# A change to a kernel

A Trainium2 kernel in Tile for eight cores. Each change is traced through the code before it is run; then its result is given, and at the end why.

## The inputs

From the reference program:

~~~python
kernel_name = 'mk_prb_d2_jaxref_r8_e7b4b1'
~~~

The reference program's inputs, by name, type and shape, before any split over the cores:

~~~text
L0_attn_x: bfloat16 [4, 1024, 128]
L0_attn_ln1_w: bfloat16 [128]
L0_attn_ln1_b: bfloat16 [128]
L0_attn_Wqk: bfloat16 [32, 128]
L0_attn_bqk: bfloat16 [32]
L0_attn_Wv: bfloat16 [256, 128]
L0_attn_bv: bfloat16 [256]
L0_attn_Wg: bfloat16 [256, 128]
L0_attn_bg: bfloat16 [256]
L0_attn_Wo: bfloat16 [128, 256]
L0_attn_bo: bfloat16 [128]
L0_attn_ln2_w: bfloat16 [128]
L0_attn_ln2_b: bfloat16 [128]
L0_attn_gamma: bfloat16 [4, 32]
L0_attn_beta: bfloat16 [4, 32]
L0_attn_pos_emb: bfloat16 [65]
L0_ffn_centroids: bfloat16 [64, 128]
L0_ffn_expert_biases: bfloat16 [64]
L0_ffn_Ws_up: bfloat16 [128, 64]
L0_ffn_Ws_down: bfloat16 [64, 128]
L0_ffn_W_up: bfloat16 [64, 128, 64]
L0_ffn_W_down: bfloat16 [64, 64, 128]
L1_attn_Wv: bfloat16 [128, 128]
L1_attn_bv: bfloat16 [128]
L1_attn_Wo: bfloat16 [128, 128]
L1_attn_bo: bfloat16 [128]
L1_ffn_gate_w: bfloat16 [8, 128]
L1_ffn_gate_b: bfloat16 [8]
L1_ffn_w0: bfloat16 [8, 256, 128]
L1_ffn_b0: bfloat16 [8, 256]
L1_ffn_w1: bfloat16 [8, 256, 128]
L1_ffn_b1: bfloat16 [8, 256]
L1_ffn_w2: bfloat16 [8, 128, 256]
L1_ffn_b2: bfloat16 [8, 128]
~~~

## The kernel

This version passes the check below. Parts that the changes do not touch are left out, as marked.

~~~python
from contextlib import ExitStack
import numpy as np
import ml_dtypes
from concourse import mybir, bass
from concourse.libnrt import PhysicalAddress, get_dma_mask_from_physical, logical_to_physical_core_id
BF = mybir.dt.bfloat16
HF = mybir.dt.float16
F32 = mybir.dt.float32
ACT = mybir.ActivationFunctionType
ALU = mybir.AluOpType
AX = mybir.AxisListType
EPS = 1e-5
SAFE = 60.0 * 8.0 ** 0.5
SHRINK = 2.0 ** -40
GROUP = [list(range(8))]
def input_shard_spec():
    return {
        "L0_attn_x": (("core_a", "core_b"), "hbm", None),
        "L0_ffn_W_up": (("core_a", "core_b", "hbm"), None, None),
        "L0_ffn_W_down": (("core_a", "core_b", "hbm"), None, None),
        "L1_ffn_w0": (("core_a", "core_b", "hbm"), None, None),
        "L1_ffn_w1": (("core_a", "core_b", "hbm"), None, None),
        "L1_ffn_w2": (("core_a", "core_b", "hbm"), None, None),
        "L1_attn_Wv": ("hbm", None),
        "L1_attn_bv": ("hbm",),
    }
def _consts():
    c = np.zeros((128, 128 * 3 + 127), np.float32)
    c[:, 0:128] = np.eye(128)
    for m in range(128):
        h, d = divmod(m, 32)
        c[h * 32 + (d + 16) % 32, 128 + m] = 1.0
    for m in range(128):
        c[32 * (m // 32) + 8, 256 + m] = 1.0
    for m in range(127):
        c[min(abs(m - 63), 32), 384 + m] = 1.0
    return c.astype(ml_dtypes.bfloat16)
# ... lines 38 to 51 left out
def _peer(arm, rank):
    base = arm.logical - arm.logical % 8
    phys = logical_to_physical_core_id(base + rank, arm.node_id_4, trn_type="TRN2")
    return phys, PhysicalAddress.from_phys(phys), get_dma_mask_from_physical(arm.pa.phys, phys)
def kernel(tc, ins, outs):
    nc = tc.nc
    V, S, T, P = nc.vector, nc.scalar, nc.tensor, nc.gpsimd
    sp = nc.sync
# ... lines 60 to 63 left out
    EN = mybir.EngineType
    with tc.sbuf_pool(name="per", bufs=1) as per, tc.psum_pool(name="ps", bufs=2) as ps, ExitStack() as stp, ExitStack() as st0, ExitStack() as st1, ExitStack() as st2:
        l0 = st0.enter_context(tc.sbuf_pool(name="l0", bufs=1))
        pools = {"wk": l0, "sb": l0, "px": stp.enter_context(tc.psum_pool(name="px0", bufs=2))}
        def big(name, shape=(128, 2, 512), dt=F32):
            return pools["px"].tile(list(shape), dt, name=name, tag="big", bufs=2)
        def unit(name, shape=(128, 512), dt=F32):
            return pools["px"].tile(list(shape), dt, name=name, tag="unit", bufs=2)
        def tq32(name):
            return pools["px"].tile([128, 512], F32, name=name, tag="tq", bufs=2)
        def tp32(name):
            return ps.tile([128, 512], F32, name=name, tag="tp", bufs=2)
        def tpbf(name, shape, dt=BF):
            return ps.tile(shape, dt, name=name, tag="tp", bufs=2)
        def acc(name, shape=(128, 512)):
            return ps.tile(list(shape), F32, name=name, tag="acc", bufs=2)
        def keep(name, shape, dt=BF, bufs=1):
            return per.tile(list(shape), dt, name=name, bufs=bufs)
        def sb(name, shape, dt=BF):
            return pools["sb"].tile(list(shape), dt, name=name)
        def wkt(shape, dt, name, bufs=2):
            return pools["wk"].tile(list(shape), dt, name=name, bufs=bufs)
        def after(inst, earlier):
            tc.add_manual_dep(inst.ins, earlier.ins.name, mybir.DependencyInfo(mybir.DependencyClass.NoSync, mybir.DependencyReason.DATA), reason="order")
# ... lines 88 to 90 left out
        xall = keep("xall", [128, 2, 512])
# ... lines 92 to 97 left out
        sp.dma_start(out=x_sb[:].rearrange("p (s u) d -> p s u d", s=2), in_=ins["L0_attn_x"][0, :, :].rearrange("(s p u) d -> p s u d", s=2, u=2))
# ... lines 99 to 101 left out
        sp.dma_start(out=wupm[:], in_=ins["L0_ffn_W_up"][:, :, :].rearrange("e d f -> d e f"))
# ... lines 103 to 106 left out
        sp.dma_start(out=cst[:], in_=cst_d[:, :])
# ... lines 108 to 117 left out
        sp.dma_start(out=wqkn[:], in_=ins["L0_attn_Wqk"][:, :])
        wvn = sb("wvn", [128, 2, 128])
        sp.dma_start(out=wvn[:], in_=ins["L0_attn_Wv"][:, :].rearrange("(c p) d -> p c d", c=2))
        wgn = sb("wgn", [128, 2, 128])
        sp.dma_start(out=wgn[:], in_=ins["L0_attn_Wg"][:, :].rearrange("(c p) d -> p c d", c=2))
        pe_col = sb("pe_col", [33, 1])
        sp.dma_start(out=pe_col[:], in_=ins["L0_attn_pos_emb"][0:33].unsqueeze(1))
        rows = keep("rows", [128, 736])
        P.memset(rows[:].bitcast(mybir.dt.uint32), 0)
        sp.dma_start(out=rows[0:1, 32:288], in_=ins["L0_attn_bv"][:].unsqueeze(0))
        sp.dma_start(out=wdnm[:], in_=ins["L0_ffn_W_down"][:, :, :].rearrange("e f d -> (e f) d").rearrange("(k p) d -> p k d", p=128))
        rope = sb("rope", [128, 2, 512], HF)
        pid = sp.partition_id()
        sp.dma_start(out=rope[:], in_=rope_d[bass.ds((pid % 2) * 128, 128), :].rearrange("p (a n) -> p a n", a=2))
        wsu = sb("wsu", [128, 64])
        sp.dma_start(out=wsu[:], in_=ins["L0_ffn_Ws_up"][:, :])
        wsd = sb("wsd", [64, 128])
        sp.dma_start(out=wsd[:], in_=ins["L0_ffn_Ws_down"][:, :])
        won = sb("won", [128, 256])
        sp.dma_start(out=won[:], in_=ins["L0_attn_Wo"][:, :])
        sp.dma_start(out=rows[0:1, 608:736], in_=ins["L0_attn_ln2_b"][:].unsqueeze(0))
        wn = sb("wn", [128, 6, 128])
        ln2w = sb("ln2w", [128, 128])
        ld = {}
        sp.dma_start(out=wn[:, 2:4, :], in_=ins["L1_ffn_w1"][0, :, :].rearrange("(c p) d -> p c d", c=2))
        sp.dma_start(out=wn[:, 0:2, :], in_=ins["L1_ffn_w0"][0, :, :].rearrange("(c p) d -> p c d", c=2))
        sp.dma_start(out=wn[:, 4:6, :], in_=ins["L1_ffn_w2"][0, :, :].rearrange("d (c p) -> d c p", c=2))
        sp.dma_start(out=ln2w[:], in_=ins["L0_attn_ln2_w"][:].unsqueeze(0).to_broadcast([128, 128]))
        sp.dma_start(out=rows[0:1, 288:416], in_=ins["L0_attn_bo"][:].unsqueeze(0))
# ... lines 147 to 176 left out
        cc = st2.enter_context(tc.collective(replica_groups=GROUP, shared_outs=[kvr[:], xall[:], ev[:], wup[:], wdn[:]] + [w[:] for w in wl1], sems=8))
        def swap_send(dst, src, sem):
            for arm in tc.SwitchCoreId([EN.Pool], n=512):
                _, pa, m = _peer(arm, (arm.logical % 8) ^ 1)
                cc.remote_dma(dst, src, remote_sem=cc.sems[sem], pid=pa.pnc, routing_id=pa.rid, dma_engine_mask=m)
        def swap_wait(dst, sem):
            for arm in tc.SwitchCoreId([EN.Pool], n=512):
                _, pa, m = _peer(arm, (arm.logical % 8) ^ 1)
                cc.wait_inc(cc.sems[sem], bin(m).count("1"), acquire=[dst])
        def spread(dst, src, sem):
            return cc.remote_dma_broadcast_einops(dst, src, remote_sem=cc.sems[sem], repeat="R p f -> S p R f")
        def transp(dst, src):
            T.transpose(dst, src, (idh[:] if src.dtype == HF else ident)[0:src.shape[0], 0:src.shape[0]])
        def ln_stats(src3, name, n=4):
            st = keep("st_" + name, [128, n, 6], F32)
            mv = keep("mv_" + name, [128, n, 2], F32)
            for t in range(n):
                V.bn_stats(st[:, t, :], src3[:, t, :])
            for t in range(n):
                V.bn_aggr(mv[:, t, :], st[:, t, :])
            return mv
        def rstd_of(mv, name, n=4):
            ve = keep("ve_" + name, [128, n], F32)
            V.tensor_scalar(ve[:], mv[:, :, 1], 1.0, EPS, ALU.mult, ALU.add)
            rs = keep("rs_" + name, [128, n], F32)
            P.tensor_tensor(rs[:], ve[:], mhalf[:, 0:n], ALU.pow)
            return rs
# ... lines 204 to 211 left out
        V.tensor_copy(idf[:], ident)
        idh = keep("idh", [128, 128], HF)
        V.tensor_copy(idh[:], ident)
        def warm(n):
            dm = unit("dm")
            for _ in range(n):
                T.matmul(dm[:], warmt[:, 0:128], warmt[:], start=True, stop=True)
# ... lines 219 to 225 left out
        xnT32 = sb("xnT32", [128, 512], F32)
        xnT = sb("xnT", [128, 512], HF)
        pts = [acc("pt_xn0"), acc("pt_xn1")]
        for t in range(4):
# ... lines 230 to 235 left out
        V.tensor_copy(sel[:], ident[:, 0:32].unsqueeze(2).to_broadcast([128, 32, 64]))
        xh = sb("xh", [128, 4, 128], HF)
        for t in range(4):
            P.tensor_scalar(xh[:, t, :], x_sb[:, t, :], mv0[:, t, 0:1], rs0b[:, t:t + 1], ALU.subtract, ALU.mult)
            if t == 1:
                cc.wait_inc(cc.sems[3], n_up, acquire=[wup[:]])
        n_dn = spread(wdn[:].rearrange("p (r e) f -> p r (e f)", r=8), wdnm[:].rearrange("p e f -> p (e f)"), 4)
        warm(3)
        affs = [acc("aff%d" % h, (128, 2, 64)) for h in H2]
        for t in range(4):
            T.matmul(affs[t // 2][:, t % 2, :], xnT32[:, 128 * t:128 * t + 128], centT[:], start=True, stop=True)
        yffs, hss, hws, st = {}, {}, {}, {}
        cwb = {}
        cw_d = [nc.dram_tensor("cw_d%d" % h, [64, 256], HF) for h in H2]
        def shared_up(h):
            psh = tp32("psh")
            T.matmul(psh[0:64, 0:256], wsu[:], xnT[:, 256 * h:256 * h + 256], start=True, stop=True)
            st["psh"] = psh
        def shared_act(h):
            st["hsh"] = wkt([64, 256], HF, "hsh")
            S.activation(st["hsh"][:], st["psh"][0:64, 0:256], ACT.Silu)
        def shared_down(h):
            hsh = st["hsh"]
            yffs[h] = acc("yff%d" % h, (128, 2, 128))
            for t in range(2):
                T.matmul(yffs[h][:, t, :], ident, x_sb[:, 2 * h + t, :], start=(t == 0), stop=False, skip_group_check=True)
                T.matmul(yffs[h][:, t, :], ones[:, 0:128], rows[:, 608:736], start=False, stop=False, skip_group_check=True)
                T.matmul(yffs[h][:, t, :], hsh[:, 128 * t:128 * t + 128], wsd[:], start=False, stop=False, skip_group_check=True)
        pus = {}
        def U(k, n=2):
            for i in ((0, 1) if n == 2 else (n,)):
                h, q = divmod(k, 8)
                pus[k, i] = unit("pu", (128, 2, 256))
                for j in H2:
                    kk = 4 * q + 2 * i + j
                    T.matmul(pus[k, i][:, j, :], wup[:, 2 * kk:2 * kk + 2, :].rearrange("p a b -> p (a b)"), xnT[:, 256 * h:256 * h + 256], start=True, stop=True)
        def H(k, n=2):
            for i in ((0, 1) if n == 2 else (n,)):
                if i == 0:
                    hss[k] = wkt([128, 4, 256], HF, "hs", bufs=11)
                S.activation(hss[k][:, 2 * i:2 * i + 2, :].rearrange("p a b -> p (a b)"), pus[k, i][:].rearrange("p a b -> p (a b)"), ACT.Silu)
        def UH(k):
            for i in H2:
                U(k, i)
                H(k, i)
        pcs = {}
        def PC(k):
            h, q = divmod(k, 8)
            for i in H2:
                pc = tq32("pc")
                for j in H2:
                    kk = 4 * q + 2 * i + j
                    T.matmul(pc[:, 256 * j:256 * j + 256], sel[:, 2 * kk:2 * kk + 2, :].rearrange("p a b -> p (a b)"), cwT[h][:], start=True, stop=True)
                pcs[k, i] = pc
        def M(k):
            hws[k] = hss[k]
            for i in H2:
                V.tensor_tensor(hws[k][:, 2 * i:2 * i + 2, :], hss[k][:, 2 * i:2 * i + 2, :], pcs[k, i][:].rearrange("p (a b) -> p a b", a=2), ALU.mult)
        def mul(k, eng):
            h, q = divmod(k, 8)
            hws[k] = hss[k]
            eng.tensor_tensor(hws[k][:], hss[k][:], cwb[h, q // 4][:, 4 * (q % 4):4 * (q % 4) + 4, :], ALU.mult)
        def down(k):
            h, q = divmod(k, 8)
            for j in range(4):
                kk = 4 * q + j
                for t in range(2):
                    T.matmul(yffs[h][:, t, :], hws[k][:, j, 128 * t:128 * t + 128], wdn[:, kk, :], start=False, stop=(kk == 31), skip_group_check=True)
        def r2(shape, dt, name):
            return [wkt(shape, dt, name) for h in H2]
        biased, th, top8, repl = r2([128, 2, 64], F32, "biased"), r2([128, 2, 64], F32, "th"), r2([128, 2, 8], F32, "top8"), r2([128, 2, 64], F32, "repl")
        msk, wsel, wsum, wrec = r2([128, 2, 64], F32, "msk"), r2([128, 2, 64], F32, "wsel"), r2([128, 2], F32, "wsum"), r2([128, 2], F32, "wrec")
        cw, cwT = r2([128, 2, 64], HF, "cw"), r2([128, 256], HF, "cwT")
        for h in H2:
            P.memset(cwT[h][64:128, :], 0.0)
        vcol = sb("vcol", [128, 7], F32)
        wqkT = sb("wqkT", [128, 4, 32])
        x1T = sb("x1T", [128, 512], HF)
        wvgT = sb("wvgT", [128, 4, 128])
        wvT, wgT = wvgT[:, 0:2, :], wvgT[:, 2:4, :]
        vr = sb("vr", [1, 127])
        toe = nc.dram_tensor("toe", [64, 127], BF)
# ... lines 318 to 325 left out
        H(1, 0)
        pxh = tpbf("pt_xh", [128, 512], HF)
        for t in range(4):
            transp(pxh[:, 128 * t:128 * t + 128], xh[:, t, :])
# ... lines 330 to 369 left out
        pcw = ps.tile([64, 512], HF, name="pt_cw", tag="acc", bufs=2)
# ... lines 371 to 377 left out
        sp.dma_start(out=toe[:, :].unsqueeze(0), in_=vr[:].unsqueeze(1).to_broadcast([1, 64, 127]))
        def cw_load(h, q):
            cwb[h, q] = wkt([128, 16, 256], HF, "cwb", bufs=3)
            for a in H2:
                src = cw_d[h][:, :].rearrange("(k a) n -> a k n", a=2)[a:a + 1, 16 * q:16 * q + 16, :].to_broadcast([64, 16, 256])
                sp.dma_start(out=cwb[h, q][64 * a:64 * a + 64, :, :], in_=src)
# ... lines 384 to 389 left out
        b2n, bvb, gb1 = ld["b2n"], ld["bvb"], ld["gb1"]
        hh = sb("hh", [128, 512], HF)
        vtok = sb("vtok", [128, 4, 256], HF)
        r1 = sb("r1", [128, 512], HF)
        r2_ = sb("r2_", [128, 512], HF)
        ra = sb("ra", [64, 512], HF)
        rb = sb("rb", [64, 512], HF)
        gate = sb("gate", [128, 2, 512], HF)
        def PV(i):
            pv = unit("pv", (128, 2, 256))
            for b in H2:
                T.matmul(pv[:, b, :], x1T[:, 256 * i + 128 * b:256 * i + 128 * b + 128], wvT.rearrange("p a b -> p (a b)"), start=True, stop=False)
                T.matmul(pv[:, b, :], ones[:, 0:128], rows[:, 32:288], start=False, stop=True)
            S.activation(vtok[:, 2 * i:2 * i + 2, :].rearrange("p a b -> p (a b)"), pv[:].rearrange("p a b -> p (a b)"), ACT.Silu)
        def g_hh():
            V.tensor_scalar(hh[:], qk[:], vcol[:, 2:3], vcol[:, 3:4], ALU.mult, ALU.add)
            phs = tp32("phs")
            T.matmul(phs[:], perm, hh[:], start=True, stop=True)
            P.tensor_tensor(r1[:], hh[:], rope[:, 0, :], ALU.mult)
            st["phs"] = phs
        def g_rope():
            V.tensor_tensor(r2_[:], st["phs"][:], rope[:, 1, :], ALU.mult)
            V.tensor_tensor(ra[:], r1[0:64, :], r2_[0:64, :], ALU.add)
            V.tensor_tensor(rb[:], r1[64:128, :], r2_[64:128, :], ALU.add)
        def g_gate(c):
            pg = unit("pg")
            T.matmul(pg[:], wgT[:, c, :], x1T[:], start=True, stop=True)
            S.activation(gate[:, c, :], pg[:], ACT.Silu, bias=vcol[:, 4 + c:5 + c])
        def g_quad():
            psq = tp32("psq")
            T.matmul(psq[:], ident, btab[:].unsqueeze(1).to_broadcast([128, 4, 128]), start=True, stop=False, skip_group_check=True)
            for b in range(4):
                T.matmul(psq[:, 128 * b:128 * b + 128], rb[0:32, 128 * b:128 * b + 128], ra[0:32, 128 * b:128 * b + 128], start=False, stop=True, skip_group_check=True)
            pt = tpbf("pt_lk", [128, 4, 32], HF)
            for b in range(4):
                T.transpose(pt[:, b, :], rb[32:64, 128 * b:128 * b + 128], idh[32:64, 32:64], tile_position=(32, 0))
            st["psq"], st["plk"] = psq, pt
        lktok = sb("lktok", [128, 4, 32], HF)
        att = sb("att", [128, 4, 128], F32)
        att2 = sb("att2", [128, 4, 128], HF)
        def g_quad_act():
            S.mul(lktok[:], st["plk"][:], 1.0 / 16.0)
            S.activation(att[:], st["psq"][:].rearrange("p (a b) -> p a b", a=4), ACT.Relu)
        def g_att2():
            V.tensor_tensor(att2[:], st["psq"][:].rearrange("p (a b) -> p a b", a=4), att[:], ALU.mult)
        def g_kv():
            pkv = tp32("pkv")
            for b in range(4):
                T.matmul(pkv[32:64, 0:256], lktok[:, b, :], vtok[:, b, :], start=(b == 0), stop=(b == 3), tile_position=(0, 32))
            st["pkv"] = pkv
        def g_kvx():
            S.copy(kvx[32:64, :], st["pkv"][32:64, 0:256])
            swap_send(kvr[:], kvx[:], 0)
        def g_wo():
            pw = tpbf("pwo", [128, 2, 128])
            for c in H2:
                transp(pw[:, c, :], won[:, 128 * c:128 * c + 128])
            woT = sb("woT", [128, 2, 128])
            S.copy(woT[:], pw[:])
            st["woT"] = woT
        kvs = sb("kvs", [64, 256], HF)
        og = sb("og", [128, 2, 512], HF)
        def g_out(c):
            if c == 0:
                V.tensor_tensor(kvs[32:64, :], kvx[32:64, :], kvr[32:64, :], ALU.add)
            po = tp32("po")
            for b in range(4):
                T.matmul(po[:, 128 * b:128 * b + 128], vtok[:, b, 128 * c:128 * c + 128], att2[:, b, :], start=(b == 0), stop=False, skip_group_check=True)
            T.matmul(po[:], kvs[32:64, 128 * c:128 * c + 128], ra[32:64, :], start=False, stop=True, skip_group_check=True, tile_position=(32, 0))
            V.tensor_tensor(og[:, c, :], po[:], gate[:, c, :], ALU.mult)
        ylw = sb("ylw", [128, 4, 128], F32)
        def g_proj_a():
            woT = st["woT"]
            pyt = tp32("py")
            py = pyt[:].rearrange("p (t d) -> p t d", t=4)
            for t in range(4):
                for c in range(2):
                    T.matmul(py[:, t, :], og[:, c, 256 * (t // 2):256 * (t // 2) + 256].rearrange("e (p u) -> e u p", u=2)[:, t % 2, :], woT[:, c, :], start=(c == 0), stop=False)
                T.matmul(py[:, t, :], ones[:, 0:128], rows[:, 288:416], start=False, stop=True)
            mvy = ln_stats(py, "y")
            st["rsy"] = rstd_of(mvy, "y")
            for t in range(4):
                V.scalar_tensor_tensor(ylw[:, t, :], py[:, t, :], mvy[:, t, 0:1], ln2w[:], ALU.subtract, ALU.mult)
        x1 = keep("x1", [128, 4, 128], F32)
        xb32 = keep("xb32", [128, 4, 128], F32)
        xbT = keep("xbT", [128, 512])
        xbT32 = keep("xbT32", [128, 512], F32)
        gbc = [keep("gbc%d" % h, [128, 8, 256]) for h in H2]
        wgT8 = keep("wgT8", [8, 512])
        wg_d = [nc.dram_tensor("wg_d%d" % h, [8, 256], BF) for h in H2]
        bcol = keep("bcol", [128, 32], F32)
        gwT = keep("gwT", [128, 8], F32)
        wvT1 = keep("wvT1", [128, 64])
        wvp = keep("wvp", [128, 8, 32])
        bvp = keep("bvp", [1, 8, 32])
        bvc = keep("bvc", [128, 2], F32)
        wop = keep("wop", [128, 16, 4, 32])
        woT1 = keep("woT1", [128, 16, 128])
        vaug = keep("vaug", [128, 8, 8, 32])
        wm = [sb("wm%d" % k, [128, 2, 128]) for k in range(3)]
        n_w = {}
        def w_prep(k):
            pw = tpbf("pwl", [128, 2, 128])
            for j in H2:
                transp(pw[:, j, :], wn[:, 2 * k + j, :])
            S.copy(wm[k][:], pw[:])
            n_w[k] = spread(wl1[k][:].rearrange("p e j h -> p e (j h)"), wm[k][:].rearrange("p j h -> p (j h)"), 5 + k)
        def w_wait(k):
            cc.wait_inc(cc.sems[5 + k], n_w[k], acquire=[wl1[k][:]])
        def l1_small_pe():
            st['pw2'] = pw = tpbf("pw2", [128, 8, 128])
            transp(pw[:, 0, 0:32], ld["b01n"][:])
            transp(pw[:, 1, 0:8], ld["gwn"][:])
            transp(pw[:, 2, 0:64], ld["wv1n"][:])
        def l1_small(ld):
            pw = st['pw2']
            V.tensor_copy(bcol[:], pw[:, 0, 0:32])
            V.tensor_copy(gwT[:], pw[:, 1, 0:8])
            V.tensor_copy(wvT1[:], pw[:, 2, 0:64])
        def l1_pool(ld):
            P.memset(bvp[:], 0.0)
            P.tensor_copy(bvp[:, :, 0:8], rows[0:1, 416:480].rearrange("p (h j) -> p h j", j=8))
            P.memset(wvp[:], 0.0)
            P.tensor_copy(wvp[:, :, 0:8], wvT1[:].rearrange("p (h j) -> p h j", j=8))
            P.memset(vaug[:].rearrange("p a b c -> p (a b c)").bitcast(mybir.dt.uint32), 0)
            P.memset(vaug[:, :, :, 8:9], 1.0)
        def l1_pool2(ld):
            P.memset(wop[:].rearrange("p a b c -> p (a b c)").bitcast(mybir.dt.uint32), 0)
            P.tensor_copy(wop[:, :, :, 0:8], ld["wo1n"][:].rearrange("p (q j) -> p q j", j=8).unsqueeze(2).to_broadcast([128, 16, 4, 8]))
        def l1_bias():
            pbv = tp32("pbv")
            for s in H2:
                T.matmul(pbv[:, s:s + 1], bvp[:, 4 * s:4 * s + 4, :].rearrange("p a b -> p (a b)"), ones[0:1, 0:1], start=True, stop=True)
            V.tensor_copy(bvc[:], pbv[:, 0:2])
        def wo_prep(hlf):
            pw = tpbf("pw3", [128, 8, 128])
            for j in range(8):
                transp(pw[:, j, :], wop[:, 8 * hlf + j, :, :].rearrange("p a b -> p (a b)"))
            V.tensor_copy(woT1[:, 8 * hlf:8 * hlf + 8, :], pw[:])
        def l1_norm_a(h):
            for t in H2:
                V.scalar_tensor_tensor(x1[:, 2 * h + t, :], ylw[:, 2 * h + t, :], st["rsy"][:, 2 * h + t:2 * h + t + 1], yffs[h][:, t, :], ALU.mult, ALU.add)
            mv1 = ln_stats(x1[:, 2 * h:2 * h + 2, :], "l1%d" % h, 2)
            st["mv1"], st["rs1"] = mv1, rstd_of(mv1, "l1%d" % h, n=2)
        def l1_norm_b(h):
            mv1, rs1 = st["mv1"], st["rs1"]
            pt = tp32("pt_xb")
            for t in H2:
                V.tensor_scalar(xb32[:, 2 * h + t, :], x1[:, 2 * h + t, :], mv1[:, t, 0:1], rs1[:, t:t + 1], ALU.subtract, ALU.mult)
                T.transpose(pt[:, 128 * t:128 * t + 128], xb32[:, 2 * h + t, :], idf[:])
            S.copy(xbT[:, 256 * h:256 * h + 256], pt[:, 0:256])
            V.tensor_copy(xbT32[:, 256 * h:256 * h + 256], pt[:, 0:256])
        def l1_router_a(h, gb1):
            lgp = tp32("lgp")
            lgv = lgp[:, 0:16].rearrange("p (t e) -> p t e", e=8)
            for t in H2:
                T.matmul(lgv[:, t, :], xbT32[:, 256 * h + 128 * t:256 * h + 128 * t + 128], gwT[:], start=True, stop=True)
            lg = keep("lg%d" % h, [128, 2, 8], F32)
            V.tensor_tensor(lg[:], lgv, gb1[:].unsqueeze(1).to_broadcast([128, 2, 8]), ALU.add)
            srt = keep("srt%d" % h, [128, 2, 8], F32)
            for t in H2:
                V.max(srt[:, t, :], lg[:, t, :])
            df = keep("df%d" % h, [128, 2, 1], F32)
            V.tensor_tensor(df[:], srt[:, :, 0:1], srt[:, :, 1:2], ALU.subtract)
            dt_ = keep("dt%d" % h, [128, 2, 1], F32)
            S.activation(dt_[:], df[:], ACT.Tanh, scale=0.5)
            m1 = keep("m1%d" % h, [128, 2, 8], F32)
            V.tensor_tensor(m1[:], lg[:], srt[:, :, 0:1].to_broadcast([128, 2, 8]), ALU.is_equal)
            m2 = keep("m2%d" % h, [128, 2, 8], F32)
            V.tensor_tensor(m2[:], lg[:], srt[:, :, 1:2].to_broadcast([128, 2, 8]), ALU.is_ge)
            wlo = keep("wlo%d" % h, [128, 2, 1], F32)
            V.tensor_scalar(wlo[:], dt_[:], -0.5, 0.5, ALU.mult, ALU.add)
            V.tensor_tensor(m1[:], m1[:], dt_[:].to_broadcast([128, 2, 8]), ALU.mult)
            V.tensor_tensor(m2[:], m2[:], wlo[:].to_broadcast([128, 2, 8]), ALU.mult)
            wg8 = keep("wg8%d" % h, [128, 2, 8])
            V.tensor_tensor(wg8[:], m1[:], m2[:], ALU.add)
            st["wg8"] = wg8
        def l1_router_b(h):
            wg8 = st["wg8"]
            pt = tpbf("pt_wg", [8, 256])
            for t in H2:
                transp(pt[:, 128 * t:128 * t + 128], wg8[:, t, :])
            V.tensor_copy(wgT8[:, 256 * h:256 * h + 256], pt[:])
            sp.dma_start(out=wg_d[h][:, :], in_=wgT8[:, 256 * h:256 * h + 256])
            sp.dma_start(out=gbc[h][:], in_=wg_d[h][:, :].unsqueeze(0).to_broadcast([128, 8, 256]))
        g1s, g2s, ats, p0s = {}, {}, {}, {}
        def f_up(n):
            h, q = divmod(n, 4)
            xs = xbT[:, 256 * h:256 * h + 256]
            g1s[n] = keep("g1", [128, 4, 256], bufs=6)
            for i in H2:
                ph1 = unit("ph1", (128, 2, 256))
                for j in H2:
                    T.matmul(ph1[:, j, :], w1T[:, 2 * q + i, j, :], xs, start=True, stop=True)
                for j in H2:
                    m = 2 * i + j
                    S.activation(g1s[n][:, m, :], ph1[:, j, :], ACT.Silu, bias=bcol[:, 16 + 4 * q + m:17 + 4 * q + m])
        def f_gate(n):
            h, q = divmod(n, 4)
            g2s[n] = keep("g2", [128, 4, 256], bufs=3)
            eng = V if n in (0, 3, 6) else P
            eng.tensor_tensor(g2s[n][:].rearrange("p (e c) n -> p e c n", c=2), g1s[n][:].rearrange("p (e c) n -> p e c n", c=2),
                              gbc[h][:, 2 * q:2 * q + 2, :].unsqueeze(2).to_broadcast([128, 2, 2, 256]), ALU.mult)
        def f_lin(n):
            h, q = divmod(n, 4)
            xs = xbT[:, 256 * h:256 * h + 256]
            ats[n] = keep("at", [128, 4, 256], bufs=3)
            for i in H2:
                ph0 = tp32("ph0")
                for j in (2 * i, 2 * i + 1):
                    T.matmul(ph0[:, 256 * (j % 2):256 * (j % 2) + 256], w0T[:, 2 * q + j // 2, j % 2, :], xs, start=True, stop=True)
                for j in (2 * i, 2 * i + 1):
                    V.scalar_tensor_tensor(ats[n][:, j, :], ph0[:, 256 * (j % 2):256 * (j % 2) + 256], bcol[:, 4 * q + j:4 * q + j + 1], g2s[n][:, j, :], ALU.add, ALU.mult)
        def f_init():
            y1 = acc("y1", (128, 4, 128))
            for t in range(4):
                T.matmul(y1[:, t, :], ones[:, 0:128], rows[:, 480:608], start=(t == 0), stop=False, skip_group_check=True)
            st["y1"] = y1
        def f_bias(h):
            for t in H2:
                T.matmul(st["y1"][:, 2 * h + t, :], wgT8[:, 256 * h + 128 * t:256 * h + 128 * t + 128], b2n[:], start=False, stop=False, skip_group_check=True)
        def f_down(n):
            h, q = divmod(n, 4)
            for j in range(4):
                for t in range(2):
                    T.matmul(st["y1"][:, 2 * h + t, :], ats[n][:, j, 128 * t:128 * t + 128], w2T[:, 2 * q + j // 2, j % 2, :],
                             start=False, stop=(q == 3 and j == 3), skip_group_check=True)
        pT = keep("pT", [128, 2, 2, 512])
        def heads(s, hf, eng):
            pp = tp32("pp")
            T.matmul(pp[:], wvp[:, 4 * s:4 * s + 4, :].rearrange("p a b -> p (a b)"), xall[:, hf, :], start=True, stop=True)
            if eng is S:
                S.activation(pT[:, s, hf, :], pp[:], ACT.Identity, bias=bvc[:, s:s + 1])
            else:
                V.tensor_scalar(pT[:, s, hf, :], pp[:], bvc[:, s:s + 1], None, ALU.add)
        def values(hf):
            pvt = tp32("pvt")
            pv4 = pvt[:, 0:256].rearrange("p (k n) -> p k n", k=4)
            for t in range(4):
                T.matmul(pv4[:, t, :], xall[:, hf, 128 * t:128 * t + 128], wvT1[:], start=True, stop=True)
            V.tensor_tensor(vaug[:, 4 * hf:4 * hf + 4, :, 0:8], pv4.rearrange("p k (h j) -> p k h j", j=8),
                            bvb[:].rearrange("p (h j) -> p h j", j=8).unsqueeze(1).to_broadcast([128, 4, 8, 8]), ALU.add)
# ... lines 632 to 663 left out
        H(7, 0)
        g_kvx()
        cc.wait_inc(cc.sems[4], n_dn, acquire=[wdn[:]])
        shared_down(0)
        U(7, 1)
        H(7, 1)
        mul(4, V)
        down(0)
        UH(8)
        mul(6, V)
        g_wo()
        UH(9)
        down(1)
        w_prep(1)
        swap_wait(kvr[:], 0)
        down(2)
        UH(10)
        down(3)
        mul(8, P)
        g_out(0)
        g_out(1)
        down(4)
        mul(7, V)
        UH(11)
        shared_up(1)
# ... lines 689 to 699 left out
        UH(13)
        l1_norm_a(0)
        down(8)
        mul(11, P)
# ... lines 704 to 712 left out
        mul(14, V)
        l1_small(ld)
        l1_router_a(0, gb1)
        down(13)
        mul(15, V)
        down(11)
        w_wait(1)
        f_up(0)
        down(14)
        l1_router_b(0)
        down(15)
        f_up(1)
        l1_pool(ld)
        f_init()
        l1_norm_a(1)
        f_up(2)
        l1_bias()
        f_up(3)
        f_bias(0)
        w_wait(0)
        w_wait(2)
        l1_norm_b(1)
        for arm in tc.SwitchCoreId([EN.Pool], n=512):
            r = arm.logical % 8
            _, pa, m = _peer(arm, r ^ 1)
            cc.remote_dma(xall[:, r % 2, :], xbT[:], remote_sem=cc.sems[1], pid=pa.pnc, routing_id=pa.rid, dma_engine_mask=m)
            P.tensor_copy(xall[:, r % 2, :], xbT[:])
            cc.wait_inc(cc.sems[1], bin(m).count("1"), acquire=[xall[:]])
        f_gate(0)
        f_up(4)
        l1_router_a(1, gb1)
        l1_router_b(1)
        f_gate(1)
        f_lin(0)
        f_up(5)
        f_gate(2)
        f_down(0)
        f_lin(1)
        heads(0, 0, V)
        heads(0, 1, V)
        f_gate(3)
        f_up(6)
        values(0)
        values(1)
        f_down(1)
        f_lin(2)
        f_gate(4)
        f_up(7)
        f_bias(1)
        f_down(2)
        f_lin(3)
        f_gate(5)
        f_gate(6)
        base = keep("base", [128, 4, 128], F32)
        def f_done():
            f_down(7)
            V.tensor_tensor(base[:], st["y1"][:], x1[:], ALU.add)
        pre = S.preload_act_table_set("natural_log_exp_and_others")
        st0.close()
        stp.close()
        pools["px"] = stp.enter_context(tc.psum_pool(name="px1", bufs=2, reuse_waits="tile"))
        l1 = st0.enter_context(tc.sbuf_pool(name="l1", bufs=1, reuse_waits="tile"))
        pools["sb"] = pools["wk"] = l1
        chunks = [[(0, 0, 4)], [(0, 4, 4)], [(1, 1, 4)], [(1, 5, 3), (7, 7, 1)], [(2, 2, 4)], [(2, 6, 2), (6, 6, 2)],
                  [(3, 3, 4)], [(3, 7, 1), (5, 5, 3)], [(4, 4, 4)]]
        GE = (EN.PE, EN.Activation, EN.DVE, EN.Pool, EN.SP)
# ... lines 779 to 789 left out
        def scores(step, u):
            s, ci = step
            pTs = pT[:, s, :, :].rearrange("p a b -> p (a b)")
            sc = big("sc")
            off = 0
            for (i, j0, n) in chunks[ci]:
                for g in (2 * u, 2 * u + 1):
                    T.matmul(sc[:, g % 2, off:off + 128 * n], pTs[32 * g:32 * g + 32, 128 * i:128 * i + 128],
                             pTs[32 * g:32 * g + 32, 128 * j0:128 * (j0 + n)], start=True, stop=True, tile_position=(32 * g, 0),
                             skip_group_check=True)
                off += 128 * n
            S.activation(Es[s][:, 2 * u:2 * u + 2, ci, :], sc[:], ACT.Exp, scale=sc_inv)
        avs = {}
        def av_of(s):
            if s not in avs:
                avs[s] = [acc("av0"), acc("av1")]
            return avs[s]
        def av_direct(s, ci):
            av = av_of(s)
            off = 0
            for (i, j0, n) in chunks[ci]:
                j = j0
                while j < j0 + n:
                    je = min(j0 + n, 4 if j < 4 else 8)
                    o = off + 128 * (j - j0)
                    for g in range(4):
                        T.matmul(av[j // 4][32 * g:32 * g + 32, 128 * (j % 4):128 * (j % 4) + 128 * (je - j)],
                                 vaug[:, i, 4 * s + g, :], Es[s][:, g, ci, o:o + 128 * (je - j)],
                                 start=(i == 0), stop=(i == 7), tile_position=(0, 32 * g), skip_group_check=True)
                    j = je
                off += 128 * n
        def flip(s, grp):
            ptt = tpbf("ptt", [128, 2, 4, 128])
            for r, (i, j) in enumerate(grp):
                cj, off = where[(i, j)]
                for g in range(4):
                    transp(ptt[:, r, g, :], Es[s][:, g, cj, off:off + 128])
            ET = wkt([128, 2, 4, 128], BF, "ET", bufs=8)
            V.tensor_copy(ET[:, 0:len(grp)], ptt[:, 0:len(grp)])
            return ET
        def av_flip(s, grp, ET):
            av = av_of(s)
            for r, (i, j) in enumerate(grp):
                for g in range(4):
                    T.matmul(av[i // 4][32 * g:32 * g + 32, 128 * (i % 4):128 * (i % 4) + 128],
                             vaug[:, j, 4 * s + g, :], ET[:, r, g, :], start=False, stop=(j == 7), tile_position=(0, 32 * g), skip_group_check=True)
        osbs = {}
        def norm_a(s):
            for hf in range(2):
                osbs[s, hf] = wkt([128, 512], BF, "osb")
                if s == 0 or hf == 1:
                    V.tensor_scalar(osbs[s, hf][:], av_of(s)[hf][:], SHRINK, None, ALU.mult)
                else:
                    S.mul(osbs[s, hf][:], av_of(s)[hf][:], SHRINK)
        def norm_b(s):
            for hf in range(2):
                osb = osbs[s, hf][:]
                pss = tp32("pss")
                T.matmul(pss[:], bsel, osb, start=True, stop=True)
                lns = wkt([128, 512], F32, "lns")
                S.activation(lns[:], pss[:], ACT.Ln)
                rc = wkt([128, 512], BF, "rc")
                S.activation(rc[:], lns[:], ACT.Exp, scale=-1.0)
                for u in range(2):
# ... lines 854 to 856 left out
        flag = {}
        def guard_a():
            flag["sq"] = wkt([128, 64, 8], F32, "sq", bufs=1)
            va = vaug[:].rearrange("p k h j -> p (k h) j")[:, :, 0:8]
            P.tensor_tensor(flag["sq"][:], va, va, ALU.mult)
        def guard_b():
            n2 = wkt([128, 64], F32, "n2", bufs=1)
            V.reduce_sum(n2[:], flag["sq"][:], AX.X)
            flag["nm"] = wkt([128, 1], F32, "nm", bufs=1)
            V.reduce_max(flag["nm"][:], n2[:], AX.X)
        def guard_c():
            flag["pm"] = tp32("pm")
            T.transpose(flag["pm"][0:1, 0:128], flag["nm"][:], idf[:])
        def guard_d():
            gm = wkt([1, 1], F32, "gm", bufs=1)
            V.reduce_max(gm[:], flag["pm"][0:1, 0:128], AX.X)
            flag["gi"] = wkt([1, 1], mybir.dt.int32, "gi", bufs=1)
            V.tensor_scalar(flag["gi"][:], gm[:], SAFE, None, ALU.is_gt)
        def guard_e():
            flag["v"] = nc.values_load(flag["gi"][0:1, 0:1], engines=GE, min_val=0, max_val=1)
        def exact_attention():
            osf = wkt([128, 2, 1024], BF, "osf", bufs=1)
            with tc.For_i(0, 1024, 128) as q0:
                for s in range(2):
                    pTs = pT[:, s, :, :].rearrange("p a b -> p (a b)")
                    qt = wkt([128, 128], BF, "qt")
                    V.tensor_copy(qt[:], pTs[:, bass.ds(q0, 128)])
                    avx = acc("avx")
                    for g in range(4):
                        sc = big("scx")
                        for k in range(2):
                            T.matmul(sc[:, k, :], qt[32 * g:32 * g + 32, :], pTs[32 * g:32 * g + 32, 512 * k:512 * k + 512],
                                     start=True, stop=True, tile_position=(32 * g, 0), skip_group_check=True)
                        scf = sc[:].rearrange("p a b -> p (a b)")
                        mx = wkt([128, 1], F32, "mx")
                        V.reduce_max(mx[:], scf, AX.X)
                        V.tensor_scalar(mx[:], mx[:], -sc_inv, None, ALU.mult)
                        Ex = wkt([128, 1024], BF, "Ex")
                        S.activation(Ex[:], scf, ACT.Exp, scale=sc_inv, bias=mx[:])
                        px = tpbf("px", [128, 8, 128])
                        for k in range(8):
                            transp(px[:, k, :], Ex[:, 128 * k:128 * k + 128])
                        Ext = wkt([128, 8, 128], BF, "Ext")
                        V.tensor_copy(Ext[:], px[:])
                        for k in range(8):
                            T.matmul(avx[32 * g:32 * g + 32, 0:128], vaug[:, k, 4 * s + g, :], Ext[:, k, :], start=(k == 0), stop=(k == 7),
                                     tile_position=(0, 32 * g), skip_group_check=True)
                    V.tensor_copy(osf[:, s, bass.ds(q0, 128)], avx[:, 0:128])
            for s in range(2):
                for hf in range(2):
                    osbs[s, hf] = osf[:, s, 512 * hf:512 * hf + 512]
                norm_b(s)
        steps = [(s, ci) for s in range(2) for ci in range(9)]
        def seq(*fs):
            return lambda: [f() for f in fs]
        late = {1: seq(lambda: f_down(3), lambda: f_lin(4), lambda: f_gate(7)), 2: seq(lambda: f_down(4), lambda: f_lin(5)),
                3: seq(lambda: heads(1, 0, V), lambda: f_down(5), lambda: f_lin(6)), 4: seq(lambda: heads(1, 1, V), lambda: f_down(6), lambda: f_lin(7)),
                5: f_done, 10: guard_a, 13: guard_b, 15: guard_c, 17: guard_d, 26: guard_e, 20: lambda: wo_prep(0), 22: lambda: wo_prep(1)}
        l1_pool2(ld)
        fresh, avq = [], []
        slot = 0
        normed = -100
        def flip_next():
            if not fresh:
                return
            s = fresh[0][0]
            grp = [f[1] for f in fresh[:2] if f[0] == s]
            del fresh[:len(grp)]
            avq.append((slot, s, "f", (grp, flip(s, grp))))
        def drain_av(s_max, before):
            while avq and avq[0][0] < before and avq[0][1] <= s_max:
                _, s, kind, arg = avq.pop(0)
                if kind == "d":
                    av_direct(s, arg)
                else:
                    av_flip(s, *arg)
        for n in range(len(steps) + 1):
            for u in range(2):
                slot += 1
                if n < len(steps):
                    scores(steps[n], u)
                if u == 1 and n >= 1:
                    s, ci = steps[n - 1]
                    fresh += [(s, (i, j0 + k)) for (i, j0, nn) in chunks[ci] for k in range(nn) if i != j0 + k]
                    avq.append((slot - 1, s, "d", ci))
                if slot in late:
                    late[slot]()
                if slot == normed + 2:
                    norm_b(0)
                if normed < 0 and not any(f[0] == 0 for f in fresh) and any(f[0] == 1 for f in fresh):
                    drain_av(0, slot + 1)
                    norm_a(0)
                    normed = slot
                drain_av((1 if normed >= 0 and slot >= normed + 2 else 0) if slot >= 6 else -1, slot - 1)
                flip_next()
                if len(fresh) > 4:
                    flip_next()
        while fresh:
            slot += 1
            drain_av(1, slot)
            flip_next()
        drain_av(1, slot + 1)
        norm_a(1)
        norm_b(1)
        with tc.If(flag["v"] != 0):
            exact_attention()
        pw_ = [big("pwo0"), big("pwo1")]
        onv = onrm[:].rearrange("p s u (v x) a b c -> p s u v x (a b c)", v=2)
        for qi in range(16):
            w0, u = qi // 2, qi % 2
            for g in range(4):
                T.matmul(pw_[g // 2][:, g % 2, 0:128], woT1[32 * g:32 * g + 8, qi, :],
                         onv[32 * g:32 * g + 8, :, u, :, w0, :], start=(qi == 0), stop=(qi == 15), tile_position=(32 * g, 0),
                         skip_group_check=True)
        yT = sb("yT", [128, 4, 4, 32])
        for k in range(2):
            dst = yT[:, :, 2 * k:2 * k + 2, :].rearrange("e t g w -> e g t w")
            src = pw_[k][:, :, 0:128].rearrange("e g (t w) -> e g t w", t=4)
            if k == 0:
                S.copy(dst, src)
            else:
                V.tensor_copy(dst, src)
        pf = tpbf("pf", [128, 4, 128])
# ... lines 980 to 982 left out
        V.tensor_tensor(fin[:], pf[:], base[:], ALU.add)
        for arm in tc.SwitchCoreId([mybir.EngineType.Pool], n=512):
            r = arm.logical % 8
            _, pa, m = _peer(arm, 0)
            cc.remote_dma(ev[:, r, :], fin[:].rearrange("p a b -> p (a b)"), remote_sem=cc.sems[2], pid=pa.pnc, routing_id=pa.rid, dma_engine_mask=m)
            if r == 0:
                tot = 0
                for q in range(8):
                    src, _, _ = _peer(arm, q)
                    tot += bin(get_dma_mask_from_physical(src, arm.pa.phys)).count("1")
                cc.wait_inc(cc.sems[2], tot, acquire=[ev[:]])
        st1.close()
        st2.close()
        sp.dma_start(out=out[:, :, :].rearrange("b (h p u) d -> p (b h) (u d)", h=4, u=2), in_=ev[:].rearrange("p r (s f) -> p (r s) f", s=2))
~~~

## The check

Each version is built for the chip and then run in the instruction-level simulator with its race detector on. The run must end, and the outputs must be finite and agree with the reference within bounds. A version can fail by a data race, a semaphore race, a deadlock, NaN or inf, wrong values, a read of memory that it has not written, or a refusal by the build. The simulator fills memory that was never written with NaN and refuses most reads of bytes that still belong to an earlier tile. Tile gives a tile its slot at its first write; tiles of one tag take their slots in the order in which the code first writes them, while other ready work may be reordered; a deadlock over slots is found when the kernel is built.

## Change 1, to the kernel above

~~~diff
--- before.py
+++ after.py
@@ -272,7 +272,7 @@
         def H(k, n=2):
             for i in ((0, 1) if n == 2 else (n,)):
                 if i == 0:
-                    hss[k] = wkt([128, 4, 256], HF, "hs", bufs=11)
+                    hss[k] = wkt([128, 4, 256], HF, "hs", bufs=9)
                 S.activation(hss[k][:, 2 * i:2 * i + 2, :].rearrange("p a b -> p (a b)"), pus[k, i][:].rearrange("p a b -> p (a b)"), ACT.Silu)
         def UH(k):
             for i in H2:
@@ -475,7 +475,8 @@
         xbT = keep("xbT", [128, 512])
         xbT32 = keep("xbT32", [128, 512], F32)
         gbc = [keep("gbc%d" % h, [128, 8, 256]) for h in H2]
-        wgT8 = keep("wgT8", [8, 512])
+        wgT8 = keep("wgT8", [128, 512])
+        b2p = keep("b2p", [128, 128])
         wg_d = [nc.dram_tensor("wg_d%d" % h, [8, 256], BF) for h in H2]
         bcol = keep("bcol", [128, 32], F32)
         gwT = keep("gwT", [128, 8], F32)
@@ -513,6 +514,10 @@
             P.tensor_copy(wvp[:, :, 0:8], wvT1[:].rearrange("p (h j) -> p h j", j=8))
             P.memset(vaug[:].rearrange("p a b c -> p (a b c)").bitcast(mybir.dt.uint32), 0)
             P.memset(vaug[:, :, :, 8:9], 1.0)
+        def l1_pool0(ld):
+            P.memset(wgT8[:].bitcast(mybir.dt.uint32), 0)
+            P.memset(b2p[:].bitcast(mybir.dt.uint32), 0)
+            P.tensor_copy(b2p[0:8, :], ld["b2n"][:])
         def l1_pool2(ld):
             P.memset(wop[:].rearrange("p a b c -> p (a b c)").bitcast(mybir.dt.uint32), 0)
             P.tensor_copy(wop[:, :, :, 0:8], ld["wo1n"][:].rearrange("p (q j) -> p q j", j=8).unsqueeze(2).to_broadcast([128, 16, 4, 8]))
@@ -569,14 +574,14 @@
             pt = tpbf("pt_wg", [8, 256])
             for t in H2:
                 transp(pt[:, 128 * t:128 * t + 128], wg8[:, t, :])
-            V.tensor_copy(wgT8[:, 256 * h:256 * h + 256], pt[:])
-            sp.dma_start(out=wg_d[h][:, :], in_=wgT8[:, 256 * h:256 * h + 256])
+            V.tensor_copy(wgT8[0:8, 256 * h:256 * h + 256], pt[:])
+            sp.dma_start(out=wg_d[h][:, :], in_=wgT8[0:8, 256 * h:256 * h + 256])
             sp.dma_start(out=gbc[h][:], in_=wg_d[h][:, :].unsqueeze(0).to_broadcast([128, 8, 256]))
         g1s, g2s, ats, p0s = {}, {}, {}, {}
         def f_up(n):
             h, q = divmod(n, 4)
             xs = xbT[:, 256 * h:256 * h + 256]
-            g1s[n] = keep("g1", [128, 4, 256], bufs=6)
+            g1s[n] = keep("g1", [128, 4, 256], bufs=8)
             for i in H2:
                 ph1 = unit("ph1", (128, 2, 256))
                 for j in H2:
@@ -587,7 +592,7 @@
         def f_gate(n):
             h, q = divmod(n, 4)
             g2s[n] = keep("g2", [128, 4, 256], bufs=3)
-            eng = V if n in (0, 3, 6) else P
+            eng = V if n in (0, 2) else P
             eng.tensor_tensor(g2s[n][:].rearrange("p (e c) n -> p e c n", c=2), g1s[n][:].rearrange("p (e c) n -> p e c n", c=2),
                               gbc[h][:, 2 * q:2 * q + 2, :].unsqueeze(2).to_broadcast([128, 2, 2, 256]), ALU.mult)
         def f_lin(n):
@@ -607,7 +612,7 @@
             st["y1"] = y1
         def f_bias(h):
             for t in H2:
-                T.matmul(st["y1"][:, 2 * h + t, :], wgT8[:, 256 * h + 128 * t:256 * h + 128 * t + 128], b2n[:], start=False, stop=False, skip_group_check=True)
+                T.matmul(st["y1"][:, 2 * h + t, :], wgT8[:, 256 * h + 128 * t:256 * h + 128 * t + 128], b2p[:], start=False, stop=False, skip_group_check=True)
         def f_down(n):
             h, q = divmod(n, 4)
             for j in range(4):
@@ -673,6 +678,7 @@
         mul(6, V)
         g_wo()
         UH(9)
+        l1_pool0(ld)
         down(1)
         w_prep(1)
         swap_wait(kvr[:], 0)
@@ -723,46 +729,44 @@
         down(15)
         f_up(1)
         l1_pool(ld)
+        l1_norm_a(1)
         f_init()
-        l1_norm_a(1)
+        f_gate(0)
         f_up(2)
-        l1_bias()
-        f_up(3)
-        f_bias(0)
-        w_wait(0)
-        w_wait(2)
         l1_norm_b(1)
         for arm in tc.SwitchCoreId([EN.Pool], n=512):
             r = arm.logical % 8
             _, pa, m = _peer(arm, r ^ 1)
             cc.remote_dma(xall[:, r % 2, :], xbT[:], remote_sem=cc.sems[1], pid=pa.pnc, routing_id=pa.rid, dma_engine_mask=m)
             P.tensor_copy(xall[:, r % 2, :], xbT[:])
-            cc.wait_inc(cc.sems[1], bin(m).count("1"), acquire=[xall[:]])
-        f_gate(0)
+        f_gate(1)
+        f_up(3)
+        w_wait(0)
+        w_wait(2)
+        l1_bias()
+        f_bias(0)
         f_up(4)
+        f_lin(0)
         l1_router_a(1, gb1)
-        l1_router_b(1)
-        f_gate(1)
-        f_lin(0)
         f_up(5)
         f_gate(2)
+        f_lin(1)
         f_down(0)
-        f_lin(1)
+        f_up(6)
+        l1_router_b(1)
+        swap_wait(xall[:], 1)
+        f_gate(3)
+        f_lin(2)
+        f_up(7)
         heads(0, 0, V)
         heads(0, 1, V)
-        f_gate(3)
-        f_up(6)
+        f_down(1)
         values(0)
         values(1)
-        f_down(1)
-        f_lin(2)
-        f_gate(4)
-        f_up(7)
         f_bias(1)
         f_down(2)
-        f_lin(3)
+        f_gate(4)
         f_gate(5)
-        f_gate(6)
         base = keep("base", [128, 4, 128], F32)
         def f_done():
             f_down(7)
@@ -891,12 +895,12 @@
                         mx = wkt([128, 1], F32, "mx")
                         V.reduce_max(mx[:], scf, AX.X)
                         V.tensor_scalar(mx[:], mx[:], -sc_inv, None, ALU.mult)
-                        Ex = wkt([128, 1024], BF, "Ex")
+                        Ex = wkt([128, 1024], BF, "Ex", bufs=1)
                         S.activation(Ex[:], scf, ACT.Exp, scale=sc_inv, bias=mx[:])
                         px = tpbf("px", [128, 8, 128])
                         for k in range(8):
                             transp(px[:, k, :], Ex[:, 128 * k:128 * k + 128])
-                        Ext = wkt([128, 8, 128], BF, "Ext")
+                        Ext = wkt([128, 8, 128], BF, "Ext", bufs=1)
                         V.tensor_copy(Ext[:], px[:])
                         for k in range(8):
                             T.matmul(avx[32 * g:32 * g + 32, 0:128], vaug[:, k, 4 * s + g, :], Ext[:, k, :], start=(k == 0), stop=(k == 7),
@@ -909,9 +913,10 @@
         steps = [(s, ci) for s in range(2) for ci in range(9)]
         def seq(*fs):
             return lambda: [f() for f in fs]
-        late = {1: seq(lambda: f_down(3), lambda: f_lin(4), lambda: f_gate(7)), 2: seq(lambda: f_down(4), lambda: f_lin(5)),
-                3: seq(lambda: heads(1, 0, V), lambda: f_down(5), lambda: f_lin(6)), 4: seq(lambda: heads(1, 1, V), lambda: f_down(6), lambda: f_lin(7)),
-                5: f_done, 10: guard_a, 13: guard_b, 15: guard_c, 17: guard_d, 26: guard_e, 20: lambda: wo_prep(0), 22: lambda: wo_prep(1)}
+        late = {1: seq(lambda: f_lin(3)), 2: seq(lambda: f_down(3), lambda: f_lin(4), lambda: f_gate(6)), 3: seq(lambda: f_down(4), lambda: f_lin(5), lambda: f_gate(7)),
+                4: seq(lambda: f_down(5), lambda: heads(1, 0, V)), 5: lambda: f_lin(6), 6: seq(lambda: f_down(6), lambda: heads(1, 1, V)),
+                7: lambda: f_lin(7), 8: f_done,
+                10: guard_a, 13: guard_b, 15: guard_c, 17: guard_d, 26: guard_e, 20: lambda: wo_prep(0), 22: lambda: wo_prep(1)}
         l1_pool2(ld)
         fresh, avq = [], []
         slot = 0
@@ -947,7 +952,7 @@
                     drain_av(0, slot + 1)
                     norm_a(0)
                     normed = slot
-                drain_av((1 if normed >= 0 and slot >= normed + 2 else 0) if slot >= 6 else -1, slot - 1)
+                drain_av((1 if normed >= 0 and slot >= normed + 2 else 0) if slot >= 9 else -1, slot - 1)
                 flip_next()
                 if len(fresh) > 4:
                     flip_next()
~~~

### Trace

1. Hunks in order.
 - `hs` goes from 11 to 9 buffers.
 - `wgT8` grows to [128,512], and `b2p` [128,128] is new.
 - `l1_pool0` memsets both tiles on Pool and copies `b2n` into `b2p[0:8]`.
 - `l1_router_b` writes and sends only `wgT8[0:8]`.
 - `g1` goes from 6 to 8 buffers.
 - `f_gate` runs on Vector for n = 0 and 2.
 - `f_bias` contracts over 128 rows with `b2p`.
 - `l1_pool0(ld)` is called after `UH(9)`.
 - The stretch from `l1_norm_a(1)` to `f_gate(5)` is reordered. The wait on `sems[1]` leaves its arm and becomes `swap_wait(xall[:], 1)`.
 - `Ex` and `Ext` go to one buffer each.
 - `late` is respread over slots 1 to 8, and draining of `avq` starts at slot 9 instead of 6.

2. Does `hs` with 9 slots block? Tile k has a free slot once tiles 0 to k-9 are released by `down(0)` to `down(k-9)`. `UH(9)` needs `down(0)`, printed before `UH(8)`. `UH(10)` needs `down(1)`, printed after `UH(9)` and before `UH(10)`. `UH(11)` needs `down(2)`, also earlier. `UH(13)` needs `down(4)`, printed before `UH(11)`. k=12 needs `down(3)`, which precedes `UH(11)`. k=14 and 15 need `down(5)` and `down(6)`, which stand in left-out lines; nothing printed shows them late.

3. `wgT8` and `b2p`: who writes rows 8 to 127? `P.memset(wgT8[:].bitcast(mybir.dt.uint32), 0)` covers all 128 rows: 512 bf16 become 256 words. The same form covers `b2p`: 128 bf16, 64 words. Then `P.tensor_copy(b2p[0:8, :], ld["b2n"][:])` writes rows 0 to 7. The later `V.tensor_copy(wgT8[0:8, ...], pt[:])` overlaps the memset's bytes, so Tile orders the two. The call after `UH(9)` precedes `l1_router_b(0)`. Product rows 8 to 127 are 0 times 0, so the sum is the same as with K=8. All operands of Pool are SBUF.

4. Is `b2n` filled by then? `b2n, bvb, gb1 = ld["b2n"], ...` runs much earlier, so the name exists; its load is in a left-out part. The old matmul against 8 rows of `wgT8` fixes it at 8 partitions, matching `b2p[0:8]`.

5. Space. `g1` adds 2 x 4 x 256 x 2 = 4096 bytes per partition in `per`; `b2p` adds 256. `wgT8` already took 1024 bytes on every partition. In the first phase `hs` gives back 2 x 2048 = 4096. In the second, `Ex` and `Ext` give back 2048 each. Both phases grow by 256 bytes; the total cannot be formed from the printed lines.

6. One buffer for `Ex` and `Ext`. Per g: Exp writes `Ex`, eight transposes read it into `px`, Vector copies to `Ext`, eight matmuls read that. The next g writes `Ex` after those transposes and `Ext` after those matmuls. All these accessors come earlier in code, so there is no circle, only less overlap.

7. Rings `g1`, `g2`, `at`.
 - Eight `g1` tiles in eight slots never wait.
 - `g2` has 3: gate(3) needs lin(0), printed before; gate(4) needs lin(1); gate(5) needs lin(2), printed before `f_up(7)`. gate(6), in slot 2, needs lin(3) from slot 1. gate(7), in slot 3, needs lin(4) from slot 2.
 - `at` has 3: lin(3) needs down(0); lin(4) down(1); lin(5) down(2); lin(6) in slot 5 needs down(3) from slot 2; lin(7) in slot 7 needs down(4) from slot 3.
 - Producers: down(3) follows lin(3) of slot 1, down(4) lin(4) of slot 2, down(5) lin(5) of slot 3, down(6) lin(6) of slot 5, down(7) inside `f_done` at slot 8 lin(7) of slot 7.

 Every release and producer stands earlier.

8. Moved reads.
 - `f_gate(0)` reads `g1s[0]`, written at `f_up(0)`, and `gbc[0]`, from `l1_router_b(0)`; both come before.
 - `f_up(4)` reads the second half of `xbT`, written in `l1_norm_b(1)`, which precedes it.
 - `f_lin(0)` and `f_down(0)` follow `w_wait(0)` and `w_wait(2)`.
 - `f_bias(0)` follows `f_init()`.
 - `f_gate(4)` and `f_bias(1)` follow `l1_router_b(1)`.
 - `l1_bias` follows `l1_pool` and precedes `heads(0, 0, V)`.
 - `st["wg8"]` of h=1 is set in router_a(1) and consumed by router_b(1), after router_b(0) took h=0's.

 All reads find their writer.

9. The exchange of `xall`. The removed wait is `cc.wait_inc(cc.sems[1], bin(m).count("1"), acquire=[xall[:]])`. `swap_wait` uses the same `(arm.logical % 8) ^ 1`, so the same mask and count, once, on semaphore 1. Could Pool run it before the local copy and the send? It acquires `xall[:]`, of which `P.tensor_copy(xall[:, r % 2, :], xbT[:])` writes half, and that copy sits in the arm with the send; the dependency keeps the wait behind. The remote write lands in the peer's half, disjoint from the local copy. Readers `heads(0, 0, V)` and `values(0)` come after `swap_wait`.

 Across cores: each core now sends before `w_wait(0)`, `w_wait(2)` and the swap wait, so none of these three withholds the partner's data. `xbT` has no write after the send.

10. PSUM accumulators, tag `acc`, 2 banks. `y1` needs `yffs[0]` released, done by `l1_norm_a(0)`; putting `l1_norm_a(1)` before `f_init` also retires `yffs[1]`. Then `av0` takes one bank and `av1` needs `y1` gone, which `f_done` in slot 8 does with `V.tensor_tensor(base[:], st["y1"][:], x1[:], ALU.add)`. Would a drain write `av1` sooner? The first `drain_av` with a non-negative s is at slot 9; in slots 1 to 8 s_max is -1. The norm branch needs s=1 entries in `fresh`, past slot 20. The two moved numbers agree.

 The Trainium skill's page on PSUM says `first_mm` clears the bank's bits over the quadrants written. `f_init` starts only at t=0, and no later `y1` matmul starts, so sums survive. The `avq` order is unchanged, so d0 with start still precedes flips into `av[0]`.

11. Does the later drain overfill `ET` (8)? slot 4: fresh 3, ET1; slot 5: ET2; slot 6: +4, ET3; slot 7: ET4; slot 8: +3, ET5. Slot 9 drains entries with slot below 8, freeing ET1 to ET4, before ET6. At most 5 are held. Last trips: by slot 20 the drain lags one slot as in the earlier form.

12. Pool closing. `st0.close()` and `stp.close()` come after `f_up(7)`, the last user of `unit`. Late work uses `g1`, `g2`, `at`, `gbc`, `bcol`, `xall`, `wvp`, `pT`: those with printed declarations are `keep` tiles in `per`. `b2n` is read only in `l1_pool0`. `heads(1, 1, V)` in slot 6 precedes scores with s=1 at slot 19.

13. Weighing. No printed line gives a fault. The riskiest new access is the first write of `av1` into `y1`'s bank, closed by `if slot >= 9` against `8: f_done`; next is the split `xall` wait, closed by its acquire. Left over are the 256 bytes of growth and the unseen places of `down(5)` and `down(6)`. The forecast is a pass.

Verdict before the run: it passes the check (chance of passing: 82 in 100).

### Result

The version passed the check.

## Why change 1 passed

A near version deadlocked:

~~~text
concourse.bass_interp.DeadlockException: Deadlock detected!
Tile av1_3860 (needed by I-3905, InstMatmult from kernel.py::820) is waiting for a slot of tag 'acc' of pool 'ps' (bufs=2); all of that tag's slots are held by av0_3859, y1_1975.
If the tiles on a line above must be live at the same time, raise bufs= for their tag or give some of them another tag.
Core 0, ins I-3906, InstMatmult from kernel.py::820 deadlocked waiting for instruction I-3905, InstMatmult from kernel.py::820 to start in instruction I-3906
Core 0, ins I-3907, InstMatmult from kernel.py::820 deadlocked waiting for instruction I-3905, InstMatmult from kernel.py::820 to start in instruction I-3907
[cut]
~~~

From that version to this one:

~~~diff
--- before.py
+++ after.py
@@ -829,5 +829,5 @@
                 for g in range(4):
                     transp(ptt[:, r, g, :], Es[s][:, g, cj, off:off + 128])
-            ET = wkt([128, 2, 4, 128], BF, "ET", bufs=6)
+            ET = wkt([128, 2, 4, 128], BF, "ET", bufs=8)
             V.tensor_copy(ET[:, 0:len(grp)], ptt[:, 0:len(grp)])
             return ET
@@ -896,10 +896,10 @@
                         V.reduce_max(mx[:], scf, AX.X)
                         V.tensor_scalar(mx[:], mx[:], -sc_inv, None, ALU.mult)
-                        Ex = wkt([128, 1024], BF, "Ex")
+                        Ex = wkt([128, 1024], BF, "Ex", bufs=1)
                         S.activation(Ex[:], scf, ACT.Exp, scale=sc_inv, bias=mx[:])
                         px = tpbf("px", [128, 8, 128])
                         for k in range(8):
                             transp(px[:, k, :], Ex[:, 128 * k:128 * k + 128])
-                        Ext = wkt([128, 8, 128], BF, "Ext")
+                        Ext = wkt([128, 8, 128], BF, "Ext", bufs=1)
                         V.tensor_copy(Ext[:], px[:])
                         for k in range(8):
@@ -953,5 +953,5 @@
                     norm_a(0)
                     normed = slot
-                drain_av((1 if normed >= 0 and slot >= normed + 2 else 0) if slot >= 6 else -1, slot - 1)
+                drain_av((1 if normed >= 0 and slot >= normed + 2 else 0) if slot >= 9 else -1, slot - 1)
                 flip_next()
                 if len(fresh) > 4:
~~~

The tightest place is tag `acc` of pool `ps`, two slots. When the attention loop starts, `y1` holds one and `av0` takes the other, so `av1` must wait for `y1`. The last read of `y1` is in `f_done`, now at slot 8: `f_down(7)`, then `V.tensor_tensor(base[:], st["y1"][:], x1[:], ALU.add)`.

The first write of `av1` is the direct product of chunk 1, `(0, 4, 4)`. It enters `avq` at slot 6 stamped 5. With `if slot >= 9` nothing drains in slots 1 to 8, so that write is issued at slot 9, after `f_done`.

The near version had `if slot >= 6`. A drain at slot 7 pops stamps below 6, so the `av1` product is written there, ahead of `f_done` at slot 8. Its message says so: `av1_3860` waits for a slot "held by av0_3859, y1_1975". `I-3906` and `I-3907` wait for `I-3905` to start; likely `f_down(7)` stands behind them on the same engine, though the cut message does not name it. In the kernel before the change `5: f_done` preceded a first drain at slot 6.

The deciding rule comes from the slot rule in the check and from the message: a tile gets its slot at its first write, and where all of that tag's slots are held and the engine's order is fixed, the earlier holder's last use must not be queued behind it.

On a chip. No chip run of this version is shown, and a pass in the simulator leaves that open.

The trace in hindsight. The forecast was right, and step 10 decided it by setting `8: f_done` against the first drain at slot 9.

Step 9 is false where it says "the dependency keeps the wait behind": `cc.wait_inc` by default executes nothing on Pool. It makes later accesses of `xall` on this core, such as those in `heads` and `values`, wait for the count.

Step 11 is false for the `ET` tiles in "the drain lags one slot": `slot - 1` with a strict comparison drains a flip stamped s at s + 2, so two slots; only a direct product, stamped one slot back, drains one slot after it is queued. Its peak of 5 held tiles recounts correctly.

Steps 2 and 5 rested partly on left-out lines. The pass settles the places of `down(5)` and `down(6)` and the 256 bytes of growth as far as build and simulator go.

To carry over. When work that last reads a PSUM tile is moved later in a software-pipelined loop, find the slot where the next tile of that tag that must wait for its slot is first written and check that it is still issued after that last read.
